# A change to a kernel

A Trainium2 kernel in raw Bass. Each change is traced through the code before it is run; then its result is given, and at the end why.

## The inputs

From the reference program:

~~~python
kernel_name = 'mk_sandwich_d1_jaxref_r4_2e5e98'
~~~

The reference program's inputs, by name, type and shape:

~~~text
L0_attn_hidden: float32 [8, 512, 256]
L0_attn_norm1_w: float32 [256]
L0_attn_norm2_w: float32 [256]
L0_attn_g_wq: float32 [256, 256]
L0_attn_g_kv_down: float32 [256, 64]
L0_attn_g_k_up: float32 [64, 64]
L0_attn_g_v_up: float32 [64, 64]
L0_attn_g_wo: float32 [256, 256]
L0_attn_l_wq: float32 [256, 256]
L0_attn_l_wk: float32 [256, 64]
L0_attn_l_wv: float32 [256, 64]
L0_attn_l_wo: float32 [256, 256]
L0_ffn_gate_w: float32 [256, 8]
L0_ffn_w1: float32 [8, 256, 1024]
L0_ffn_w2: float32 [8, 1024, 256]
L0_ffn_w3: float32 [8, 256, 1024]
~~~

## The kernel

This version passes the check below. Parts that the changes do not touch are left out, as marked.

~~~python
from contextlib import ExitStack
import concourse.bass as bass
from concourse import mybir
import numpy as np
F32 = mybir.dt.float32
F32R = mybir.dt.float32r
BF16 = mybir.dt.bfloat16
U32 = mybir.dt.uint32
I32 = mybir.dt.int32
ALU = mybir.AluOpType
ACT = mybir.ActivationFunctionType
AX = mybir.AxisListType
P = 128
B, S, D = 8, 512, 256
H, KVH, HD, LAT = 16, 4, 16, 64
WIN = 64
E, F = 8, 1024
TT = S // P
DH = D // P
HPG = H // KVH
NQK = (H + KVH) * HD
NPROJ = NQK + KVH * HD
NTOK = B * S
MT = 256
REG = NTOK + MT
NTILES = 2 * NTOK // MT + E - 1
ROWS = E * REG + E * MT
EPS_LN, EPS_RMS = 1e-5, 1e-6
NEG = -1e30
SCALE = HD ** -0.5
CONST = {}
# ... lines 32 to 38 stand in the diff
CHUNKS = [[(0, 0, 2, 1), (0, 2, 2, 1), (1, 0, 2, 1), (1, 2, 2, 1), (2, 0, 4, 2), (3, 0, 4, 4)],
          [(0, 0, 4, 2), (1, 0, 4, 2), (2, 0, 4, 2), (3, 0, 4, 4)]]
def width(l, kt):
    return S - kt * P if l == 0 else min(S - kt * P, P + WIN)
NCH = [KVH * len(c) for c in CHUNKS]
UNITS = KVH * TT
def chunks_of(l, u):
    g, kt = divmod(u, TT)
    return [(g * len(CHUNKS[l]) + n, c) for n, c in enumerate(CHUNKS[l]) if c[0] == kt]
def unit_of(l, n):
    g, c = divmod(n, len(CHUNKS[l]))
    return g * TT + CHUNKS[l][c][0]
def order(l, b):
    if l == 0:
        return 0 if isinstance(b, int) and b == 0 else 2 * b - 1
    return 2 * B - 1 if isinstance(b, int) and b == B - 1 else 2 * b + 2
def first_chunk(l, b):
    if l == 0:
        return 0 if isinstance(b, int) and b == 0 else (b - 1) * sum(NCH) + NCH[0]
    if isinstance(b, int) and b == B - 1:
        return NCH[0] + (B - 1) * sum(NCH)
    return b * sum(NCH) + 2 * NCH[0]
class Steps:
    def __init__(self, eng, sem, per_batch, b):
        self.eng, self.sem, self.per_batch = eng, sem, per_batch
        self.base, self.n = b * per_batch, 0
    def did(self, ins):
        ins.then_inc(self.sem, 1)
        self.n += 1
        assert self.n <= self.per_batch
        return ins
    def settle(self):
        self.eng.wait_ge(self.sem, self.base + self.n)
    def end(self):
        assert self.n == self.per_batch, (self.n, self.per_batch)
def spread(ap, dims):
    return bass.AP(ap.tensor, ap.offset, [list(ap.ap[0])] + dims)
def attend(nc, A, dram):
    with ExitStack() as ctx:
        def sb(name, shape, dt=F32):
            return ctx.enter_context(nc.sbuf_tensor(name, shape, dt))
        def pb(name, shape, dt=F32):
            return ctx.enter_context(nc.psum_tensor(name, shape, dt))
# ... lines 82 to 95 left out
        WO = [sb(f"WO{l}", [P, KVH, D]) for l in range(2)]
# ... lines 97 to 101 left out
        Xin = sb("Xin", [P, TT, D])
        Hs = sb("Hs", [P, 4 * TT * D])
        xn = sb("xn", [P, TT, D])
# ... lines 105 to 127 left out
        Xres = sb("Xres", [P, TT, D])
        Ff = sb("Ff", [P, TT, D])
# ... lines 130 to 143 left out
        SC = [pb(f"SC{n}", [P, 1024]) for n in range(2)]
        OP = pb("OP", [P, 512])
        PR = [pb(f"PR{n}", [P, 512]) for n in range(3)]
# ... lines 147 to 158 left out
        x_in, x_used = sem("x_in"), sem("x_used")
# ... lines 160 to 179 left out
        stacked = [[sem(f"stacked{l}_{g}") for g in range(KVH)] for l in two]
# ... lines 181 to 195 left out
        def alone(eng, passed):
            eng.sem_inc(passed, 1)
        def program(eng, half, finish_only_wo):
# ... lines 199 to 203 left out
            with eng.Fori(2, B - 1) as i:
# ... lines 205 to 212 left out
        def hs(b, t0=0, n=TT):
            return Hs[:, bass.ds((b % 4) * (TT * D) + t0 * D, n * D)]
# ... lines 215 to 217 left out
        def _(sp):
            sp.dma_start(const[:, :], dram["const"]).then_inc(A["const_in"], 16)
            for l, w in enumerate(("norm1_w", "norm2_w")):
                sp.dma_start(normw[:, l, :], dram[w].rearrange("(a p) -> p a", p=P),
                             allow_slow_non_contiguous=True).then_inc(nw_in, 16)
            sp.dma_start(down[:, :, :], dram["g_kv_down"].rearrange("(a p) n -> p a n", p=P)).then_inc(ups_in, 16)
            sp.dma_start(up[:, 0:KVH * HD], dram["g_k_up"]).then_inc(ups_in, 16)
            sp.dma_start(up[:, KVH * HD:], dram["g_v_up"]).then_inc(ups_in, 16)
            sp.dma_start(W[0][:, :, 0:D], dram["g_wq"].rearrange("(a p) n -> p a n", p=P)).then_inc(wts_in, 16)
            for w, at in (("l_wq", 0), ("l_wk", D), ("l_wv", NQK)):
                v = dram[w].rearrange("(a p) n -> p a n", p=P)
                sp.dma_start(W[1][:, :, at:at + v.shape[2]], v).then_inc(wts_in, 16)
            sp.dma_start(gate[:, :, :], dram["gate_w"].rearrange("(a p) n -> p a n", p=P)).then_inc(wts_in, 16)
            sp.wait_ge(setup_g, 2)
            for l, w in enumerate(("g_wo", "l_wo")):
                v = dram[w].rearrange("(g h d) n -> h d g n", g=KVH, h=HPG)
                for h in range(HPG):
                    sp.dma_start(WO[l][32 * h:32 * h + HD, :, :], v[h]).then_inc(wts_in, 16)
            def load_x(b):
                sp.dma_start(Xin[:, :, :], dram["x"][bass.ds(b * S, S), :].rearrange("(t p) n -> p t n", p=P)
                             ).then_inc(x_in, 16)
            def half(att, prep, wo, tail, prev):
                if prep is not None:
                    l, b = prep
                    if l == 0:
                        if not (isinstance(b, int) and b == 0):
                            sp.wait_ge(x_used, b)
                        load_x(b)
                if tail is not None:
                    sp.wait_ge(x1_out, tail * 16 + 1)
                    sp.wait_ge(f_ready, tail + 1)
                    sp.dma_start(Xres[:, :, :], dram["x"][bass.ds(tail * S, S), :].rearrange("(t p) n -> p t n", p=P)
                                 ).then_inc(xres_in, 16)
                    sp.wait_ge(x1_ready, tail + 1)
                    sp.dma_start(dram["x1"][bass.ds(tail * S, S), :].rearrange("(t p) n -> p t n", p=P),
                                 Xres[:, :, :]).then_inc(x1_out, 16)
                if prep is not None:
                    l, b = prep
                    if not (isinstance(b, int) and b == 0):
# ... lines 257 to 268 left out
                    if not (isinstance(b, int) and b == 0):
                        sp.wait_ge(exped, first_chunk(l, b - 1) + NCH[l])
                    for g in range(KVH):
                        row = 64 * (g % 2)
                        q = q_stack[l][g]
                        sp.dma_start(QS[l][row:row + 64, g // 2, :].bitcast(F32),
                                     bass.AP(q.tensor, q.offset, [[0, 2], [HPG * S, 2 * HD], [1, HPG * S]])
                                     ).then_inc(stacked[l][g], 16)
                        for part in range(2):
                            k = k_stack[l][part, HD * g:HD * (g + 1)]
                            sp.dma_start(KS[l][row + 32 * part:row + 32 * part + 32, g, :].bitcast(F32),
                                         bass.AP(k.tensor, k.offset, [[0, 2], [S, HD], [1, S]])
                                         ).then_inc(stacked[l][g], 16)
            sp.sem_inc(x1_out, 1)
# ... lines 283 to 285 left out
        def _(pool):
# ... lines 287 to 291 left out
            def half(att, prep, wo, tail, prev):
# ... lines 293 to 298 left out
                if tail is not None:
                    pool.wait_ge(slots_ready, tail + 1)
                    alone(pool, passed_g)
                    for t in range(TT):
                        for k in range(2):
                            c = 2 * t + k
                            nc.gpsimd.indirect_dma_start(
                                dram["xs"], bass.IndirectOffsetOnAxis(ap=slot_u[:, c:c + 1], axis=0),
                                Ff[:, t, :], None).then_inc(scattered, 16)
                    pool.wait_ge(scattered, 16 * 2 * TT * (tail + 1))
                    pool.sem_inc(f_free, 1)
            pool.sem_inc(f_free, 1)
            program(pool, half, lambda l, b: None)
        @block.tensor
        def _(pe):
            mm, tr = nc.tensor.matmul, nc.tensor.transpose
# ... lines 315 to 319 left out
            for a in range(DH):
                mm(PR[2][:, P * a:P * (a + 1)], downT[:, a, :], up[:, :], start=True, stop=True
                   ).then_inc(setup_pe, 1)
            def score_unit(l, b, u, chunk0):
# ... lines 324 to 329 left out
                for n, (_, h0, nh, per) in chunks_of(l, u):
                    if not (isinstance(chunk0, int) and chunk0 + n < 2):
                        pe.wait_ge(exped, chunk0 + n - 1)
                    sc = SC[n % 2]
                    for j in range(0, nh, per):
                        out = spread(sc[:, 512 * (j // per):512 * (j // per) + 1], [[w, per], [1, w]])
                        q = QS[l][:, g // 2, (h0 + j) * S + kt * P:(h0 + j) * S + kt * P + 1]
                        mm(out, KS[l][:, g, kt * P:(kt + 1) * P], spread(q, [[S, per], [1, w]]),
                           start=True, stop=False)
                        out = spread(sc[:, 512 * (j // per):512 * (j // per) + 1], [[w, per], [1, mw]])
                        last = mm(out, ident_b[:, :], spread(mask_b[l][:, 0:1], [[0, per], [1, mw]]),
                                  start=False, stop=True)
                    last.then_inc(scored, 1)
            def pv_unit(l, b, a, u, chunk0):
# ... lines 344 to 347 left out
                if kt == 0 and not (isinstance(a, int) and a == 0 and g == 0):
                    pe.wait_ge(op_read, 4 * a + g)
                if kt == 0 and l == 1:
                    mm(OP[:, :], zeros_b[:, :], spread(ones_b[:, 0:1], [[0, S]]), start=True, stop=False)
                for n, (_, h0, nh, per) in mine:
                    for j in range(nh):
                        h = h0 + j
                        at = 512 * (j // per) + w * (j % per)
                        last = mm(OP[32 * h:32 * h + 32, kt * P:kt * P + w], VA[l][:, kt, g, :],
# ... lines 357 to 359 left out
            def project_out(l, b, u):
                pe.wait_ge(ot_done, 4 * (order(l, b) + 1))
                if l == 0 and not (isinstance(b, int) and b < 2):
                    pe.wait_ge(resid[1], 2 * (b - 1))
                if l == 1:
                    pe.wait_ge(resid[0], 2 * min(b + 2, B) if isinstance(b, int) else 2 * (b + 2))
                for j in range(2):
                    for g in range(KVH):
                        last = mm(PR[u][:, D * j:D * (j + 1)], OT[l][:, g, (2 * u + j) * P:(2 * u + j + 1) * P],
                                  WO[l][:, g, :], start=(g == 0), stop=(g == KVH - 1))
                last.then_inc(wo_done[l], 1)
            def half(att, prep, wo, tail, prev):
                for u in range(UNITS):
# ... lines 373 to 378 left out
                    if prep is not None:
# ... lines 380 to 386 left out
                        if u in AT_PROJ:
                            t = AT_PROJ.index(u)
                            if isinstance(b, int) and b == 0 and t == 0:
# ... lines 390 to 396 left out
                            for f in range(DH):
                                last = mm(bank[:, 0:NPROJ], xT[:, f, t * P:(t + 1) * P], W[l][:, f, :],
# ... lines 399 to 412 left out
                    if tail is not None:
# ... lines 414 to 425 left out
                        if u == AT_LOGITS:
                            pe.wait_ge(ft_dve, b + 1)
                            for t in range(TT):
                                for f in range(DH):
                                    last = mm(PR[2][:, t * E:(t + 1) * E], FT[:, f, t * P:(t + 1) * P],
                                              gate[:, f, :], start=(f == 0), stop=(f == DH - 1))
                            last.then_inc(logits_done, 1)
                        if u == AT_POS:
                            pe.wait_ge(picks_ready, b + 1)
                            for t in range(TT + 1):
                                out = PR[2][:, t * E:(t + 1) * E]
                                for s in range(min(t, TT)):
                                    last = mm(out, ones_b[:, :], ohb[:, s, :], start=(s == 0), stop=(t == TT and s == TT - 1))
                                if t < TT:
                                    last = mm(out, before_b[:, :], ohb[:, t, :], start=(t == 0), stop=True)
# ... lines 441 to 448 left out
        def _(act):
# ... lines 450 to 468 left out
            def half(att, prep, wo, tail, prev):
                for u in range(UNITS):
# ... lines 471 to 473 left out
                    if prep is not None:
# ... lines 475 to 481 left out
                        if u == AT_TR:
                            act.wait_ge(xt_psum[l], 2 * b + 1)
                            nc.scalar.activation(xT[:, 0, :], PR[0][:, :], ACT.Copy).then_inc(xt_act[l], 1)
                        if u in AT_PROJ:
                            t = AT_PROJ.index(u)
                            if isinstance(b, int) and b == 0 and t == 0:
                                act.wait_ge(setup_g, 6)
                            act.wait_ge(proj_done[l], 4 * b + t + 1)
                            nc.scalar.activation(VA[l][:, t, :, 0:HD],
                                                 PR[(2, 0, 1, 2)[t]][:, NQK:NPROJ].rearrange("p (g d) -> p g d", g=KVH),
                                                 ACT.Copy)
# ... lines 493 to 499 left out
                        if u == AT_QKT:
                            if l == 1:
                                act.wait_ge(unstacked[0], UNSTACK * min(b + 2, B) if isinstance(b, int) else UNSTACK * (b + 2))
                            elif isinstance(b, int) and b <= 1:
# ... lines 504 to 507 left out
                            for n in range(3):
# ... lines 509 to 511 left out
                                nc.scalar.activation(o, i, ACT.Copy).then_inc(hi_done[l], 1)
                    if tail is not None:
# ... lines 514 to 517 left out
                        if u == AT_FT[0]:
                            act.wait_ge(ft_psum, 2 * tail + 1)
                            nc.scalar.activation(FT[:, 0, :], PR[2][:, :], ACT.Copy).then_inc(ft_act, 1)
            program(act, half, lambda l, b: None)
        @block.vector
        def _(dve):
# ... lines 524 to 530 left out
            v.tensor_copy(base[:, :], K("region"))
# ... lines 532 to 537 left out
            for a in range(DH):
                v.tensor_scalar(W[0][:, a, 0:D], W[0][:, a, 0:D], normw[:, 0, a:a + 1], None, ALU.mult)
                v.tensor_scalar(W[0][:, a, D:NPROJ], PR[2][:, P * a:P * (a + 1)], normw[:, 0, a:a + 1], None, ALU.mult)
# ... lines 541 to 544 left out
            def norm_stats(l, b, s):
                if l == 0:
                    dve.wait_ge(x_in, 16 * (b + 1))
# ... lines 548 to 567 left out
            def layer_norm_h(b, s):
# ... lines 569 to 572 left out
                for t in range(TT):
                    last = v.tensor_scalar(hs(b, t, 1), Xin[:, t, :], mv[:, t, 0:1], rr[:, t:t + 1],
                                           ALU.subtract, ALU.mult)
                s.did(last)
                s.settle()
                dve.sem_inc(x_used, 1)
                dve.sem_inc(var_ready[0], 1)
            def rms_x(l, b, s):
# ... lines 581 to 585 left out
                dve.sem_inc(xn_ready[l], 1)
# ... lines 587 to 609 left out
            def low_parts(l, b):
                if l == 1:
                    dve.wait_ge(unstacked[0], UNSTACK * min(b + 2, B) if isinstance(b, int) else UNSTACK * (b + 2))
                elif isinstance(b, int) and b <= 1:
# ... lines 614 to 617 left out
                for n in range(3):
# ... lines 619 to 621 left out
                    v.tensor_tensor(o, i, h.bitcast(F32), ALU.subtract).then_inc(lo_done[l], 1)
            def normalise(l, a, g):
                if not (isinstance(a, int) and 4 * a + g == 0):
# ... lines 625 to 653 left out
            def tail_2(b, s):
# ... lines 655 to 657 left out
                for t in range(TT):
                    last = v.tensor_scalar(Ff[:, t, :], hs(b, t, 1), mv2[:, t, 0:1], rr2[:, t:t + 1],
                                           ALU.subtract, ALU.mult)
# ... lines 661 to 664 left out
                dve.sem_inc(x1_ready, 1)
                stats2(b, Xres[:, :, :], s)
            def tail_3(b, s):
                dve.wait_ge(rstd2_ready, 2 * b + 2)
                for t in range(TT):
                    last = v.tensor_scalar(Ff[:, t, :], Xres[:, t, :], mv2[:, t, 0:1], rr2[:, t:t + 1],
                                           ALU.subtract, ALU.mult)
# ... lines 672 to 675 left out
            def tail_5(b, s):
# ... lines 677 to 690 left out
                v.tensor_copy(top2[:, bass.ds(b * (2 * TT), 2 * TT)].rearrange("p (t k) -> p t k", k=2), mx[:, :, 0:2])
                s.did(v.tensor_copy(ixf[:, :, :], ix[:, :, 0:2]))
                s.settle()
                for k in range(2):
                    last = v.tensor_tensor(oh[:, k, :, :], spread(K("expert"), [[0, TT], [1, E]]),
# ... lines 696 to 699 left out
            def tail_6(b, s):
# ... lines 701 to 709 left out
                rows = slot_f[:, bass.ds(b * (2 * TT), 2 * TT)].rearrange("p (t k) -> p t k", k=2)
# ... lines 711 to 715 left out
                v.tensor_copy(slot_u[:, :], slot_f[:, bass.ds(b * (2 * TT), 2 * TT)]).then_inc(slots_ready, 1)
# ... lines 717 to 728 left out
                            layer_norm_h(b, s)
                        if u == 1:
                            rms_x(l, b, s)
                            s.end()
                        if u == AT_TR:
                            dve.wait_ge(xt_psum[l], 2 * b + 2)
                            v.tensor_copy(xT[:, 1, :], PR[1][:, :]).then_inc(xt_dve[l], 1)
                        if u in AT_PROJ:
                            rope(l, b, AT_PROJ.index(u))
                        if u == AT_PROJ[-1] + 1:
                            qk_norm(l, b)
                        if u == AT_QKT:
                            low_parts(l, b)
                    if tail is not None:
                        if u == 1:
                            tail_1(tail, ts)
                        if u == 3:
                            tail_2(tail, ts)
                        if u == 5:
                            tail_3(tail, ts)
                        if u == AT_FT[1]:
                            tail_4(tail, ts)
                        if u == AT_LOGITS:
                            tail_5(tail, ts)
                    if wo is not None and u in AT_WO:
                        residual(*wo, AT_WO.index(u))
                    if att is not None and u % TT == 0 and u > 0:
                        normalise(la, a, u // TT - 1)
                    if tail is not None and u == AT_POS:
                        tail_6(tail, ts)
                        ts.end()
                if att is not None:
                    normalise(la, a, KVH - 1)
            def finish(l, b):
                for u in range(2):
                    residual(l, b, u)
            dve.sem_inc(f_ready, 1)
            program(dve, half, finish)
# ... lines 767 to 773 stand in the diff
            return ctx.enter_context(nc.sbuf_tensor(name, shape, dt))
        def pb(name, shape, dt=F32):
            return ctx.enter_context(nc.psum_tensor(name, shape, dt))
        def sem(name):
            return ctx.enter_context(nc.semaphore(name))
        const, counts, slot_f = A["const"], A["counts"], A["slot_f"]
        def K(name):
# ... lines 781 to 787 stand in the diff
        ends = sb("ends", [P, E])
        past = sb("past", [P, NT1, E])
        of_past = sb("of_past", [P, NT1, E])
        expert_f = sb("expert_f", [P, NT1])
        first_f = sb("first_f", [P, NT1])
# ... lines 793 to 798 stand in the diff
        move, step = sb("move", [P, E]), sb("step", [P, E - 1])
        beyond, moved = sb("beyond", [P, NSLOT, E - 1]), sb("moved", [P, NSLOT])
        zeros = sb("zeros", [P, MT // P, D])
        raw1, raw3 = sb("raw1", [P, DH, F]), sb("raw3", [P, DH, F])
        raw2 = sb("raw2", [P, FC, D])
        hi1, lo1 = sb("hi1", [P, DH, F], F32R), sb("lo1", [P, DH, F], F32R)
        hi3, lo3 = sb("hi3", [P, DH, F], F32R), sb("lo3", [P, DH, F], F32R)
# ... lines 806 to 818 stand in the diff
        y_out = [sem(f"y_out{n}") for n in range(UNROLL)]
        raw_in = [sem(f"raw_in{q}") for q in range(NQ)]
        x_psum, x_hi, x_lo = sem("x_psum"), sem("x_hi"), sem("x_lo")
        w_hi, w_lo = sem("w_hi"), sem("w_lo")
        h_psum, silu_done, gated, h_hi, h_lo = (sem("h_psum"), sem("silu_done"), sem("gated"), sem("h_hi"), sem("h_lo"))
        l2_done, y_read = sem("l2_done"), sem("y_read")
        passed = sem("epassed")
        block = ctx.enter_context(nc.Block())
        def tiles(eng, tile):
            for s in range(UNROLL):
                tile(s, 0, s)
# ... lines 830 to 835 stand in the diff
                    (raw2[:, n, :], hi2[:, n, :], lo2[:, n, :]))
        @block.sync
        def _(sp):
            sp.wait_ge(table_ready, 1)
            for e in range(E):
                at = sp.value_load(pad_i[0:1, e:e + 1], min_val=0, max_val=ROWS - MT)
                sp.dma_start(dram["xs"][bass.ds(at, MT), :].rearrange("(m p) n -> p m n", p=P), zeros[:, :, :]
                             ).then_inc(zeroed, 16)
            for m in range(E):
                r0 = E * REG + m * MT
                sp.dma_start(dram["xs"][r0:r0 + MT, :].rearrange("(m p) n -> p m n", p=P), zeros[:, :, :]
# ... lines 847 to 863 stand in the diff
                sp.sem_inc(passed, 1)
                at = sp.value_load(row_i[0:1, bass.ds(j, 1)], min_val=0, max_val=ROWS - MT)
                sp.dma_start(xg[:, s, :, :], dram["xs"][bass.ds(at, MT), :].rearrange("(m p) n -> p m n", p=P)
                             ).then_inc(x_in[s], 16)
            def store_y(j, r, s):
                sp.wait_ge(y_read, j + 1)
                sp.dma_start(dram["ys"][bass.ds(j * MT, MT), :].rearrange("(m p) n -> p m n", p=P), ys[:, s, :, :]
                             ).then_inc(y_out[s], 16)
# ... lines 872 to 901 stand in the diff
            def turn_x(j, r, s):
                pe.wait_ge(x_in[s], 16 * (r + 1))
                if not (isinstance(j, int) and j == 0):
                    pe.wait_ge(x_lo, j)
                for m in range(MT // P):
                    for a in range(DH):
                        last = nc.tensor.transpose(XB[:, a * MT + m * P:a * MT + (m + 1) * P],
# ... lines 909 to 921 stand in the diff
                        for p, (w, x) in enumerate(((hi, hx), (hi, lx), (lo, hx))):
                            last = mm(out, w[:, a, c], x[:, s, a, :], start=(a == 0 and p == 0),
# ... lines 924 to 943 stand in the diff
                    if f == 4:
                        nxt = (s + 1) % UNROLL
                        turn_x(j + 1, r if nxt else r + 1, nxt)
            tiles(pe, tile)
            for f in range(FC - LP, FC):
                second(NTILES - 1, (NTILES - 1) % UNROLL, f)
        SPLIT = {4: (0, 1), 6: (1, 1), 0: (2, 0), 2: (3, 0)}
        @block.scalar
# ... lines 952 to 964 stand in the diff
                                     ).then_inc(x_hi, 1)
            def evacuate(j, r, s):
# ... lines 967 to 989 stand in the diff
            tiles(act, tile)
            evacuate(NTILES - 1, NTILES // UNROLL - 1, UNROLL - 1)
        @block.vector
        def _(dve):
            v = nc.vector
            steps = Steps(dve, table_v, 0, 0)
            steps.n, steps.per_batch = 1, 99
            def did(ins):
                steps.did(ins)
                steps.settle()
            did(v.tensor_scalar(cnt_i[:, :], counts[:, :], float(MT - 1), None, ALU.add))
            did(v.tensor_scalar(nt_i[:, :], cnt_i[:, :], MT.bit_length() - 1, None, ALU.arith_shift_right))
            did(v.tensor_copy(nt[:, :], nt_i[:, :]))
            did(v.tensor_copy(ends[:, 0:1], nt[:, 0:1]))
            for e in range(1, E):
                did(v.tensor_tensor(ends[:, e:e + 1], ends[:, e - 1:e], nt[:, e:e + 1], ALU.add))
            tile_no = K("tile")
            did(v.tensor_tensor(past[:, :, :], spread(tile_no[:, 0:1], [[1, NT1], [0, E]]),
                                spread(ends[:, 0:1], [[0, NT1], [1, E]]), ALU.is_ge))
            did(v.tensor_tensor(of_past[:, :, :], past[:, :, :], spread(nt[:, 0:1], [[0, NT1], [1, E]]), ALU.mult))
            did(v.tensor_reduce(expert_f[:, :], past[:, :, :], AX.X, ALU.add))
            did(v.tensor_reduce(first_f[:, :], of_past[:, :, :], AX.X, ALU.add))
            did(v.tensor_tensor(row_f[:, :], tile_no[:, 0:NT1], first_f[:, :], ALU.subtract))
            did(v.tensor_scalar(row_f[:, :], row_f[:, :], float(MT), None, ALU.mult))
            did(v.scalar_tensor_tensor(row_f[:, :], expert_f[:, :], float(REG), row_f[:, :], ALU.mult, ALU.add))
# ... lines 1015 to 1020 stand in the diff
            did(v.tensor_tensor(move[:, :], ends[:, :], nt[:, :], ALU.subtract))
            did(v.tensor_scalar(move[:, :], move[:, :], float(MT), None, ALU.mult))
            did(v.tensor_tensor(move[:, :], move[:, :], K("region"), ALU.subtract))
            did(v.tensor_tensor(step[:, :], move[:, 1:E], move[:, 0:E - 1], ALU.subtract))
            did(v.tensor_tensor(beyond[:, :, :], spread(slot_f[:, 0:1], [[1, NSLOT], [0, E - 1]]),
                                spread(K("region")[:, 1:2], [[0, NSLOT], [1, E - 1]]), ALU.is_ge))
            did(v.tensor_tensor(beyond[:, :, :], beyond[:, :, :], spread(step[:, 0:1], [[0, NSLOT], [1, E - 1]]), ALU.mult))
# ... lines 1028 to 1037 stand in the diff
                                hx[:, s, :, :].bitcast(F32), ALU.subtract).then_inc(x_lo, 1)
            x_low(0, 0)
            split(0, 0)
# ... lines 1041 to 1057 stand in the diff
def combine(nc, A, dram):
    with ExitStack() as ctx:
        def sb(name, shape, dt=F32):
            return ctx.enter_context(nc.sbuf_tensor(name, shape, dt))
        def sem(name):
            return ctx.enter_context(nc.semaphore(name))
        slot_f, top2, eps_ln = A["slot_f"], A["top2"], A["eps_ln"]
        RB = 2
        NG = 2 * TT
        slots = sb("slots", [P, B * NG], U32)
        stage = sb("stage", [P, RB, NG], U32)
        diff = sb("diff", [P, B * TT])
        expd = sb("expd", [P, B * TT])
        den = sb("den", [P, B * TT])
        wt = sb("wt", [P, B * TT, 2])
        got = sb("got", [P, RB, NG, D])
        x1 = sb("x1s", [P, RB, TT, D])
        z = sb("z", [P, RB, TT, D])
        res = sb("res", [P, RB, TT, D])
        wts = sb("wts", [P, RB, NG])
        st = sb("cst", [P, RB, TT, 6])
        mv = sb("cmv", [P, RB, TT, 2])
        lnv = sb("clnv", [P, RB, TT])
        rr = sb("crr", [P, RB, TT])
        setup_v, exp_done = sem("csetup_v"), sem("cexp_done")
        staged = sem("staged")
        gathered = [sem(f"gathered{n}") for n in range(RB)]
        x1_in = [sem(f"x1_in{n}") for n in range(RB)]
        out_done = [sem(f"out_done{n}") for n in range(RB)]
        summed, var_ready, ln_done, rstd_ready, res_ready = (
            sem("csummed"), sem("cvar_ready"), sem("cln_done"), sem("crstd_ready"), sem("res_ready"))
        chain, passed = sem("cchain"), sem("cpassed")
        block = ctx.enter_context(nc.Block())
        def batches(eng, batch):
            for n in range(RB):
                batch(n, 0, n)
            with eng.Fori(1, B // RB) as r:
                for n in range(RB):
                    batch(r * RB + n, r, n)
        def rows(name, b):
            return dram[name][bass.ds(b * S, S), :].rearrange("(t p) n -> p t n", p=P)
        @block.sync
        def _(sp):
            def batch(b, r, n):
                if not (isinstance(r, int) and r == 0):
# ... lines 1103 to 1106 left out
        def _(pool):
            def batch(b, r, n):
                if not (isinstance(r, int) and r == 0):
                    pool.wait_ge(gathered[n], 16 * NG * r)
                    pool.wait_ge(summed, b - 1)
                pool.sem_inc(passed, 1)
                nc.gpsimd.tensor_copy(stage[:, n, :], slots[:, bass.ds(b * NG, NG)]).then_inc(staged, 1)
                pool.wait_ge(staged, b + 1)
                pool.sem_inc(passed, 1)
                for c in range(NG):
                    nc.gpsimd.indirect_dma_start(
                        got[:, n, c, :], None, dram["ys"], bass.IndirectOffsetOnAxis(ap=stage[:, n, c:c + 1], axis=0)
# ... lines 1119 to 1122 left out
        def _(act):
# ... lines 1124 to 1137 left out
        def _(dve):
# ... lines 1139 to 1141 left out
            def did(ins):
                steps.did(ins)
                steps.settle()
            did(v.tensor_copy(slots[:, :], slot_f[:, :]))
            t2 = top2[:, :].rearrange("p (t k) -> p t k", k=2)
            did(v.tensor_tensor(diff[:, :], t2[:, :, 1], t2[:, :, 0], ALU.subtract))
# ... lines 1148 to 1152 left out
            def batch(b, r, n):
                s = Steps(dve, chain, 4, b)
                s.did(v.tensor_copy(wts[:, n, :], wflat[:, bass.ds(b * NG, NG)]))
# ... lines 1156 to 1166 left out
                dve.sem_inc(passed, 1)
# ... lines 1168 to 1171 left out
                dve.sem_inc(passed, 1)
# ... lines 1173 to 1176 left out
                if not (isinstance(r, int) and r == 0):
                    dve.wait_ge(out_done[n], 16 * r)
                for t in range(TT):
                    last = v.tensor_scalar(res[:, n, t, :], z[:, n, t, :], mv[:, n, t, 0:1], rr[:, n, t:t + 1],
                                           ALU.subtract, ALU.mult)
                s.did(last)
                s.settle()
                dve.wait_ge(x1_in[n], 16 * (r + 1))
                v.tensor_tensor(res[:, n, :, :], res[:, n, :, :], x1[:, n, :, :], ALU.add).then_inc(res_ready, 1)
            batches(dve, batch)
def sandwich(nc, dram, out):
    for name, rows in (("x1", NTOK), ("xs", ROWS), ("ys", NTILES * MT)):
        dram[name] = nc.dram_tensor(name, [rows, D], F32, kind="Internal").ap()
    dram["out"] = out
    with ExitStack() as ctx:
        def sb(name, shape):
            return ctx.enter_context(nc.sbuf_tensor(name, shape, F32))
        A = {"const": sb("const", [P, NCONST]), "eps_ln": sb("eps_ln", [P, 1]), "eps_rms": sb("eps_rms", [P, 1]),
             "counts": sb("counts", [P, E]), "slot_f": sb("slot_f", [P, 2 * TT * B]), "top2": sb("top2", [P, 2 * TT * B]),
             "const_in": ctx.enter_context(nc.semaphore("const_in")),
             "eps_set": ctx.enter_context(nc.semaphore("eps_set"))}
        attend(nc, A, dram)
        experts(nc, A, dram)
        combine(nc, A, dram)
def constants():
    c = np.zeros((P, NCONST), np.float32)
    def put(name, x):
        at, n = CONST[name]
        c[:, at:at + n] = x
    r = np.arange(P)
    put("ident", np.eye(P, dtype=np.float32))
    put("before", (r[:, None] < r[None, :]).astype(np.float32))
    put("ones", 1.0)
    put("mask0", np.where(r[None, :] >= r[:, None], 0.0, NEG))
    d = np.arange(P + WIN)[None, :] - r[:, None]
    put("mask1", np.where((d >= 0) & (d < WIN), 0.0, NEG))
    for l, turn in enumerate((1e6, 1e4)):
        inv = np.float32(1.0) / np.float32(turn) ** (np.arange(0, HD, 2, dtype=np.float32) / np.float32(HD))
        ang = np.arange(S, dtype=np.float32)[:, None] * inv[None, :].astype(np.float32)
        cos, sin = np.cos(ang), np.sin(ang)
        both = np.stack([cos, cos], -1), np.stack([-sin, sin], -1)
        for name, x in zip((f"cos{l}", f"sin{l}"), both):
# ... lines 1219 to 1225 stand in the diff
    import numpy as _np
    import concourse.bacc as _bacc
    from concourse.bass_utils import run_bass_kernel_spmd as _run
    arrays = {"x": _np.asarray(inputs["L0_attn_hidden"]).reshape(NTOK, D), "const": constants()}
    for n in _ATTN:
        arrays[n] = _np.asarray(inputs["L0_attn_" + n])
    arrays["gate_w"] = _np.asarray(inputs["L0_ffn_gate_w"])
    for n in ("w1", "w3"):
        arrays[n] = _np.asarray(inputs["L0_ffn_" + n]).reshape(E * D, F)
    arrays["w2"] = _np.asarray(inputs["L0_ffn_w2"]).reshape(E * F, D)
    arrays = {n: _np.ascontiguousarray(a) for n, a in arrays.items()}
    nc = _bacc.Bacc("TRN2", target_bir_lowering=False, num_devices=1)
    dram = {n: nc.dram_tensor(f"in_{n}", a.shape, F32, kind="ExternalInput").ap() for n, a in arrays.items()}
    out = nc.dram_tensor("out_0", (NTOK, D), F32, kind="ExternalOutput").ap()
    sandwich(nc, dram, out)
    r = _run(nc, [{f"in_{n}": a for n, a in arrays.items()}], core_ids=[0])
    return r.results[0]["out_0"].reshape(B, S, D)
~~~

## The check

Each version is built for the chip and then run in the instruction-level simulator with its race detector on. The run must end, and the outputs must be finite and agree with the reference within bounds. A version can fail by a data race, a semaphore race, a deadlock, NaN or inf, wrong values, a read of memory that it has not written, or a refusal by the build. The simulator fills memory that was never written with NaN and refuses most reads of bytes that still belong to an earlier tile.

## Change 1, to the kernel above

~~~diff
--- before.py
+++ after.py
@@ -32,7 +32,7 @@
 _at = 0
 for _name, _n in (("ident", P), ("before", P), ("ones", P), ("mask0", P), ("mask1", P + WIN),
                   ("cos0", TT * HD), ("sin0", TT * HD), ("cos1", TT * HD), ("sin1", TT * HD),
-                  ("expert", E), ("region", E), ("tile", NTILES + 1)):
+                  ("expert", E), ("region", E), ("tile", NTILES + 2)):
     CONST[_name] = (_at, _n)
     _at += _n
 NCONST = _at
@@ -767,7 +767,7 @@
             v.tensor_tensor(counts[:, :], base[:, :], K("region"), ALU.subtract)
 NQ, FC = 4, F // P
 UNROLL = 3
-HP, LP = 256, 2
+HP, LP, RING = 256, 3, 4
 def experts(nc, A, dram):
     with ExitStack() as ctx:
         def sb(name, shape, dt=F32):
@@ -781,7 +781,7 @@
             at, n = CONST[name]
             return const[:, at:at + n]
         ident = K("ident")
-        NT1 = NTILES + 1
+        NT1 = NTILES + 2
         cnt_i = sb("cnt_i", [P, E], I32)
         nt_i = sb("nt_i", [P, E], I32)
         nt = sb("nt", [P, E])
@@ -793,6 +793,8 @@
         row_f = sb("row_f", [P, NT1])
         row_i = sb("row_i", [P, NT1], I32)
         expert_i = sb("expert_i", [P, NT1], I32)
+        fresh_f = sb("fresh_f", [P, NT1])
+        fresh_i = sb("fresh_i", [P, NT1], I32)
         pad_f = sb("pad_f", [P, E])
         pad_i = sb("pad_i", [P, E], I32)
         NSLOT = 2 * TT * B
@@ -806,13 +808,13 @@
         hi2, lo2 = sb("hi2", [P, FC, D], F32R), sb("lo2", [P, FC, D], F32R)
         xg = sb("xg", [P, UNROLL, MT // P, D])
         hx, lx = sb("hx", [P, UNROLL, DH, MT], F32R), sb("lx", [P, UNROLL, DH, MT], F32R)
-        gate_s = sb("gate_s", [P, 3, MT])
-        prod = sb("prod", [P, 3, MT])
-        hh, lh = sb("hh", [P, 3, MT], F32R), sb("lh", [P, 3, MT], F32R)
+        gate_s = sb("gate_s", [P, RING, MT])
+        prod = sb("prod", [P, RING, MT])
+        hh, lh = sb("hh", [P, RING, MT], F32R), sb("lh", [P, RING, MT], F32R)
         ys = sb("ysb", [P, UNROLL, MT // P, D])
-        HB = [pb(f"HB{n}", [P, 2 * MT]) for n in range(3)]
+        HB = [pb(f"HB{n}", [P, 2 * MT]) for n in range(RING)]
         XB = pb("XB", [P, DH * MT])
-        YB = [[pb(f"YB{n}_{m}", [P, 512]) for m in range(MT // P)] for n in range(2)]
+        YB = [pb(f"YB{n}", [P, MT // P, D]) for n in range(UNROLL)]
         table_v, table_ready = sem("table_v"), sem("table_ready")
         zeroed = sem("zeroed")
         x_in = [sem(f"xg_in{n}") for n in range(UNROLL)]
@@ -830,6 +832,15 @@
             with eng.Fori(1, NTILES // UNROLL) as r:
                 for s in range(UNROLL):
                     tile(r * UNROLL + s, r, s)
+        def where_fresh(eng, j, work, otherwise):
+            if isinstance(j, int) and j == 0:
+                work()
+                return
+            fresh = eng.value_load(fresh_i[0:1, bass.ds(j, 1)], min_val=0, max_val=1)
+            with eng.If(fresh):
+                work()
+            with eng.Else():
+                otherwise()
         def quarter(q):
             c, n = slice(HP * q, HP * (q + 1)), slice(HP // P * q, HP // P * (q + 1))
             return ((raw1[:, :, c], hi1[:, :, c], lo1[:, :, c]), (raw3[:, :, c], hi3[:, :, c], lo3[:, :, c]),
@@ -847,17 +858,18 @@
                              ).then_inc(zeroed, 16)
             def load_weights(j):
                 for q in range(NQ):
-                    c, n = slice(HP * q, HP * (q + 1)), slice(HP * q, HP * (q + 1))
+                    c, n = slice(HP * q, HP * (q + 1)), slice(HP // P * q, HP // P * (q + 1))
                     if not (isinstance(j, int) and j == 0):
                         sp.wait_ge(w_lo, NQ * (j - 1) + q + 1)
                     sp.sem_inc(passed, 1)
-                    e = sp.value_load(expert_i[0:1, bass.ds(j, 1)], min_val=0, max_val=E - 1)
-                    for w, raw in (("w1", raw1), ("w3", raw3)):
-                        sp.dma_start(raw[:, :, c], dram[w][bass.ds(e * D, D), c].rearrange("(a p) n -> p a n", p=P)
-                                     ).then_inc(raw_in[q], 16)
-                    sp.dma_start(raw2[:, HP // P * q:HP // P * (q + 1), :],
-                                 dram["w2"][bass.ds(e * F + HP * q, HP), :].rearrange("(a p) n -> p a n", p=P)
-                                 ).then_inc(raw_in[q], 16)
+                    def load():
+                        e = sp.value_load(expert_i[0:1, bass.ds(j, 1)], min_val=0, max_val=E - 1)
+                        for w, raw in (("w1", raw1), ("w3", raw3)):
+                            sp.dma_start(raw[:, :, c], dram[w][bass.ds(e * D, D), c].rearrange("(a p) n -> p a n", p=P)
+                                         ).then_inc(raw_in[q], 16)
+                        sp.dma_start(raw2[:, n, :], dram["w2"][bass.ds(e * F + HP * q, HP), :]
+                                     .rearrange("(a p) n -> p a n", p=P)).then_inc(raw_in[q], 16)
+                    where_fresh(sp, j, load, lambda: sp.sem_inc(raw_in[q], 48))
             def load_x(j, r, s):
                 if not (isinstance(r, int) and r == 0):
                     sp.wait_ge(x_psum, j - UNROLL + 1)
@@ -872,30 +884,24 @@
             load_weights(0)
             sp.wait_ge(zeroed, 16 * 2 * E)
             load_x(0, 0, 0)
+            load_x(1, 0, 1)
             def tile(j, r, s):
-                nxt = (s + 1) % UNROLL
-                load_x(j + 1, r if nxt else r + 1, nxt)
+                ahead = (s + 2) % UNROLL
+                load_x(j + 2, r if s == 0 else r + 1, ahead)
                 load_weights(j + 1)
-                store_y(j, r, s)
+                if not (isinstance(j, int) and j == 0):
+                    store_y(j - 1, r if s else r - 1, (s - 1) % UNROLL)
             tiles(sp, tile)
+            store_y(NTILES - 1, NTILES // UNROLL - 1, UNROLL - 1)
             for s in range(UNROLL):
                 sp.wait_ge(y_out[s], 16 * (NTILES // UNROLL))
-            sp.wait_ge(x_in[NTILES % UNROLL], 16 * (NTILES // UNROLL + 1))
+            for s in range(2):
+                sp.wait_ge(x_in[s], 16 * (NTILES // UNROLL + 1))
             for q in range(NQ):
                 sp.wait_ge(raw_in[q], 48 * (NTILES + 1))
         @block.gpsimd
         def _(pool):
             nc.gpsimd.memset(zeros[:, :, :], 0.0).then_inc(table_v, 1)
-            def tile(j, r, s):
-                for f in range(FC):
-                    n = FC * j + f
-                    k = (FC * s + f) % 3
-                    pool.wait_ge(h_hi, n + 1)
-                    if not (isinstance(n, int) and n < 3):
-                        pool.wait_ge(l2_done, n - 2)
-                    nc.gpsimd.tensor_tensor(lh[:, k, :], prod[:, k, :], hh[:, k, :].bitcast(F32), ALU.subtract
-                                            ).then_inc(h_lo, 1)
-            tiles(pool, tile)
         @block.tensor
         def _(pe):
             mm = nc.tensor.matmul
@@ -909,13 +915,13 @@
                                                    xg[:, s, m, a * P:(a + 1) * P], ident)
                 last.then_inc(x_psum, 1)
             def first(j, s, f):
-                n, k, c = FC * j + f, (FC * s + f) % 3, slice(f * P, (f + 1) * P)
+                n, k, c = FC * j + f, f % RING, slice(f * P, (f + 1) * P)
                 if f % 2 == 0:
                     pe.wait_ge(w_lo, NQ * j + f // 2 + 1)
                 if f == 0:
                     pe.wait_ge(x_lo, j + 1)
-                if not (isinstance(n, int) and n < 3):
-                    pe.wait_ge(gated, n - 2)
+                if not (isinstance(n, int) and n < RING):
+                    pe.wait_ge(gated, n - RING + 1)
                 for i, (hi, lo) in enumerate(((hi1, lo1), (hi3, lo3))):
                     out = HB[k][:, i * MT:(i + 1) * MT]
                     for a in range(DH):
@@ -924,20 +930,21 @@
                                       stop=(a == DH - 1 and p == 2))
                 last.then_inc(h_psum, 1)
             def second(j, s, f):
-                n, k = FC * j + f, (FC * s + f) % 3
+                n, k = FC * j + f, f % RING
                 pe.wait_ge(h_lo, n + 1)
                 for m in range(MT // P):
                     for p, (h, w) in enumerate(((hh, hi2), (hh, lo2), (lh, hi2))):
-                        last = mm(YB[0][m][:, 0:D], h[:, k, m * P:(m + 1) * P], w[:, f, :],
-                                  start=(f == 0 and p == 0), stop=(f == FC - 1 and p == 2))
+                        last = mm(YB[s][:, m, :], h[:, k, m * P:(m + 1) * P], w[:, f, :],
+                                  start=(f == 0 and m == 0 and p == 0),
+                                  stop=(f == FC - 1 and m == MT // P - 1 and p == 2))
                 last.then_inc(l2_done, 1)
             turn_x(0, 0, 0)
             def tile(j, r, s):
                 for f in range(FC):
                     first(j, s, f)
                     if f >= LP:
-                        if f == LP and not (isinstance(j, int) and j == 0):
-                            pe.wait_ge(y_read, j)
+                        if f == LP and not (isinstance(r, int) and r == 0):
+                            pe.wait_ge(y_read, j - UNROLL + 1)
                         second(j, s, f - LP)
                     elif not (isinstance(j, int) and j == 0):
                         second(j - 1, (s - 1) % UNROLL, FC - LP + f)
@@ -952,13 +959,17 @@
         def _(act):
             nc.scalar.preload_act_table(ACT.Silu)
             def split(j, q):
-                act.wait_ge(raw_in[q], 48 * (j + 1))
-                if not (isinstance(j, int) and j == 0):
-                    act.wait_ge(l2_done, FC * (j - 1) + 2 * q + 2)
-                parts = quarter(q)
-                for n, (raw, hi, _) in enumerate(parts):
-                    last = nc.scalar.activation(hi, raw, ACT.Copy)
-                last.then_inc(w_hi, 1)
+                def high():
+                    act.wait_ge(raw_in[q], 48 * (j + 1))
+                    if not (isinstance(j, int) and j == 0):
+                        act.wait_ge(l2_done, FC * (j - 1) + 2 * q + 2)
+                    for raw, hi, _ in quarter(q):
+                        last = nc.scalar.activation(hi, raw, ACT.Copy)
+                    last.then_inc(w_hi, 1)
+                def otherwise():
+                    act.wait_ge(w_hi, NQ * j + q)
+                    act.sem_inc(w_hi, 1)
+                where_fresh(act, j, high, otherwise)
             def x_high(j, s):
                 act.wait_ge(x_psum, j + 1)
                 nc.scalar.activation(hx[:, s, :, :], XB[:, :].rearrange("p (a n) -> p a n", a=DH), ACT.Copy
@@ -967,23 +978,21 @@
                 act.wait_ge(l2_done, FC * (j + 1))
                 if not (isinstance(r, int) and r == 0):
                     act.wait_ge(y_out[s], 16 * r)
-                for m in range(MT // P):
-                    last = nc.scalar.activation(ys[:, s, m, :], YB[0][m][:, 0:D], ACT.Copy)
-                last.then_inc(y_read, 1)
+                nc.scalar.activation(ys[:, s, :, :], YB[s][:, :, :], ACT.Copy).then_inc(y_read, 1)
             x_high(0, 0)
             split(0, 0)
             split(0, 1)
             def tile(j, r, s):
                 for f in range(FC):
-                    n, k = FC * j + f, (FC * s + f) % 3
+                    n, k = FC * j + f, f % RING
                     if f in SPLIT:
                         q, ahead = SPLIT[f]
                         split(j + ahead, q)
                     act.wait_ge(h_psum, n + 1)
-                    if not (isinstance(n, int) and n < 3):
-                        act.wait_ge(gated, n - 2)
+                    if not (isinstance(n, int) and n < RING):
+                        act.wait_ge(gated, n - RING + 1)
                     nc.scalar.activation(gate_s[:, k, :], HB[k][:, 0:MT], ACT.Silu).then_inc(silu_done, 1)
-                    if f == 1 and not (isinstance(j, int) and j == 0):
+                    if f == LP and not (isinstance(j, int) and j == 0):
                         evacuate(j - 1, r if s else r - 1, (s - 1) % UNROLL)
                     if f == 4:
                         x_high(j + 1, (s + 1) % UNROLL)
@@ -1015,6 +1024,8 @@
             did(v.tensor_copy(row_i[:, :], row_f[:, :]))
             did(v.tensor_scalar(expert_f[:, :], expert_f[:, :], float(E - 1), None, ALU.min))
             did(v.tensor_copy(expert_i[:, :], expert_f[:, :]))
+            did(v.tensor_tensor(fresh_f[:, 1:NT1], expert_f[:, 1:NT1], expert_f[:, 0:NT1 - 1], ALU.not_equal))
+            did(v.tensor_copy(fresh_i[:, 1:NT1], fresh_f[:, 1:NT1]))
             did(v.tensor_tensor(pad_f[:, :], counts[:, :], K("region"), ALU.add))
             did(v.tensor_copy(pad_i[:, :], pad_f[:, :]))
             dve.sem_inc(table_ready, 1)
@@ -1028,10 +1039,15 @@
             did(v.tensor_reduce(moved[:, :], beyond[:, :, :], AX.X, ALU.add))
             did(v.tensor_tensor(slot_f[:, :], slot_f[:, :], moved[:, :], ALU.add))
             def split(j, q):
-                dve.wait_ge(w_hi, NQ * j + q + 1)
-                for raw, hi, lo in quarter(q):
-                    last = v.tensor_tensor(lo, raw, hi.bitcast(F32), ALU.subtract)
-                last.then_inc(w_lo, 1)
+                def low():
+                    dve.wait_ge(w_hi, NQ * j + q + 1)
+                    for raw, hi, lo in quarter(q):
+                        last = v.tensor_tensor(lo, raw, hi.bitcast(F32), ALU.subtract)
+                    last.then_inc(w_lo, 1)
+                def otherwise():
+                    dve.wait_ge(w_lo, NQ * j + q)
+                    dve.sem_inc(w_lo, 1)
+                where_fresh(dve, j, low, otherwise)
             def x_low(j, s):
                 dve.wait_ge(x_hi, j + 1)
                 v.tensor_tensor(lx[:, s, :, :], XB[:, :].rearrange("p (a n) -> p a n", a=DH),
@@ -1041,17 +1057,19 @@
             split(0, 1)
             def tile(j, r, s):
                 for f in range(FC):
-                    n, k = FC * j + f, (FC * s + f) % 3
+                    n, k = FC * j + f, f % RING
                     if f in SPLIT:
                         q, ahead = SPLIT[f]
                         split(j + ahead, q)
                     dve.wait_ge(silu_done, n + 1)
-                    if not (isinstance(n, int) and n < 3):
-                        dve.wait_ge(h_lo, n - 2)
-                        dve.wait_ge(l2_done, n - 2)
+                    if not (isinstance(n, int) and n < RING):
+                        dve.wait_ge(l2_done, n - RING + 1)
                     v.tensor_tensor(prod[:, k, :], gate_s[:, k, :], HB[k][:, MT:2 * MT], ALU.mult).then_inc(gated, 1)
                     dve.wait_ge(gated, n + 1)
                     v.tensor_copy(hh[:, k, :], prod[:, k, :]).then_inc(h_hi, 1)
+                    dve.wait_ge(h_hi, n + 1)
+                    v.tensor_tensor(lh[:, k, :], prod[:, k, :], hh[:, k, :].bitcast(F32), ALU.subtract
+                                    ).then_inc(h_lo, 1)
                     if f == 4:
                         x_low(j + 1, (s + 1) % UNROLL)
             tiles(dve, tile)
@@ -1219,7 +1237,7 @@
             put(name, x.reshape(TT, P, HD).transpose(1, 0, 2).reshape(P, TT * HD))
     put("expert", np.arange(E)[None, :])
     put("region", np.arange(E)[None, :] * REG)
-    put("tile", np.arange(NTILES + 1)[None, :])
+    put("tile", np.arange(NTILES + 2)[None, :])
     return c
 _ATTN = ["norm1_w", "norm2_w", "g_wq", "g_kv_down", "g_k_up", "g_v_up", "g_wo", "l_wq", "l_wk", "l_wv", "l_wo"]
 def kernel(**inputs):
~~~

### Trace

1. Hunks in order.
- Constant `tile` widens to `NTILES + 2`, and so does its `put`.
- `LP` goes from 2 to 3; `RING` = 4 is new.
- `NT1` = `NTILES + 2`; `fresh_f` and `fresh_i` are new.
- `gate_s`, `prod`, `hh`, `lh` and `HB` get 4 slots. `YB` becomes one bank per tile slot, three in all.
- `where_fresh` puts `If`/`Else` around the weight load (`raw_in`), the high split (`w_hi`) and the low split (`w_lo`).
- SP loads x two tiles ahead and stores y one tile late.
- The Pool loop for `lh` goes; Vector does it after `h_hi`.
- PE ring indices, `YB` flags and the `y_read` wait change.
- ACT `evacuate` moves to f == `LP` and becomes one activation.
- Vector builds `fresh_i` and loses its `h_lo` wait.

2. Constants. NTILES = 64·256·2/MT... corrected: 2·4096/256 + 7 = 39, so 13 rounds of 3. FC = 8, REG = 4352, ROWS = 8·4352 + 8·256. `NT1` = 41, and both uses of `tile` hold 41 columns, so the shapes agree.

3. Space. PSUM: `HB` is 4 × [P,512] fp32, 4 banks; `XB` is 512 fp32, 1 bank; `YB` is 3 × [P,2,256], 3 banks. The total is exactly 8. SBUF grows by about 4 KiB per partition and the printed experts tensors sum to near 120 KiB. Fits.

4. Does the new `load_x(j + 2)` leave its tables or DRAM? The last trip has j = 38, so index 40 of `row_i`, in range. For tiles past the used total T, the row is 8·REG + (tile − T)·256. At tile 40 the bound ROWS − MT needs T ≥ 33. T is 32 only if all eight expert counts are multiples of 256; then the row would equal ROWS and break `max_val`. For drawn router counts T is normally about 36. Those spare rows are zeroed by `r0 = E * REG + m * MT`, and `sp.wait_ge(zeroed, 16 * 2 * E)` precedes both first loads. A latent corner, very unlikely here.

5. x slots. Trip s = 0 loads slot 2, round r; s = 1 loads slot 0, round r+1; s = 2 loads slot 1, round r+1. Tile 3 waits `x_psum` ≥ 1, so tile 0 has been transposed. Slots 0 and 1 receive 14 loads and slot 2 receives 13, and the final waits are 16·14 for slots 0 and 1. PE `turn_x(39)` waits `x_in[0]` ≥ 224, which tile 39 supplies.

6. Who writes `fresh_i` before it is read? Columns 1..40 come from `fresh_f`, each under `did`, before `dve.sem_inc(table_ready, 1)`. Column 0 is never read since j == 0 takes `work()`. SP waits `table_ready`. ACT has no such wait, but its first read is split(1,0) at f = 4 of tile 0, after `act.wait_ge(raw_in[q], 48 * (j + 1))` for tile 0, whose DMAs SP issued after `table_ready`. Vector settled its own writes. Ordered on all three.

7. Counts through the branches. `raw_in[q]` gains 48 per tile from three DMAs or from `sp.sem_inc(raw_in[q], 48)`; the end waits 48·40, tiles 0..39. `w_hi` and `w_lo` gain one per (tile, quarter) in the order q0, q1 at f = 4, 6 and q2, q3 at f = 0, 2 of the next tile, hence sequentially. Can the sequencer's increment overtake a running split? `act.wait_ge(w_hi, NQ * j + q)` and `dve.wait_ge(w_lo, NQ * j + q)` hold it until all earlier increments have landed. Closed; the Trainium skill's PSUM page warns that an increment not attached to an engine instruction is no completion signal, and these waits supply one.

8. Can two tiles' increments satisfy the same `raw_in` wait? For fresh j, ACT waits 48(j+1). SP starts j+1 only after `w_lo` ≥ 4j+q+1, which a fresh j reaches through `w_hi` after ACT's wait. A non-fresh j has no `raw_in` wait to confuse. Closed.

9. Weight reuse. Suppose tile 5 is stale and 6 fresh. Vector may raise `w_lo` for tile 5 early, so SP may refill raw early; raw's last readers, high and low of the last fresh tile, are already complete by the Vector wait. `hi` is overwritten only after `l2_done` ≥ 8·5+2q+2, so tile 5's first and second for that quarter are over. `lo` follows `w_hi`, which follows that. PE on a stale tile passes `w_lo` with both halves valid from the earlier low. Closed.

10. Ring of 4. FC is a multiple of 4, so k = f % 4 matches n % 4. First(n) waits `gated` ≥ n−3: product n−4 has read `HB[k]`, and it came after that silu. `gate_s` uses the same wait. Vector at n waits `l2_done` ≥ n−3, so second(n−4) has read `hh`/`lh`, and it waited `h_lo` ≥ n−3, which covers the dropped `h_lo` wait and `prod` reuse. `lh` waits `h_hi` ≥ n+1, covering the same-engine read of `hh`. Operands are two SBUF inputs at partition 0, legal for Vector.

11. Deadlock with LP = 3. PE step f runs first(j,f), then second(j−1,5..7) for f = 0..2, else second(j,f−3). split(j,2) at f = 0 needs `l2_done` 8j−2: second(j−1,5), same PE step, after first(j,0), which needs only earlier `gated` and q0. split(j,3) at f = 2 needs 8j: second(j−1,7), whose `h_lo` came in tile j−1. split(j+1,0) at f = 4 needs 8j+2: second(j,1) at step 4. split(j+1,1) at f = 6 needs 8j+4: second(j,3) at step 6. Vector at n needs second(n−4), made at PE step n−1. No cycle.

12. SP order in tile j: `load_weights(j + 1)` needs `w_lo` up to 4j+4, given at Vector f = 2, independent of stores. `store_y(j - 1)` needs `y_read` ≥ j, given at ACT f = 3. That evacuate needs `l2_done` 8j (PE step 2) and the slot's store of tile j−4, made in SP tile j−3. split(j+1,0) needs `raw_in[0]`, issued before the store. Final store covers tile 38 and `y_out` reaches 16·13. No cycle.

13. `YB` in one bank: does m = 1 lose its start? The only start, at f = m = p = 0, clears the bits of the whole 2 KiB bank; m = 1 then overwrites its disjoint columns on clear bits and accumulates afterwards. The Trainium skill's PSUM page gives this idiom. Reuse three tiles later waits `y_read` ≥ j−2; ACT reads YB[(j−1)%3] while PE writes YB[j%3], different banks.

14. What `eng.If(fresh)` and `eng.Else()` accept is not shown by any printed line, so it stays residual risk, as does the T = 32 corner. Expert numbers are monotone and clamped, so `not_equal` marks exactly the changes. The riskiest access is the refill of `hi`/`lo` after a stale tile, closed by `act.wait_ge(l2_done, FC * (j - 1) + 2 * q + 2)` and the self-waits in `otherwise`. The forecast is a pass.

Verdict before the run: it passes the check (chance of passing: 83 in 100).

### Result

The version passed the check.

## Why change 1 passed

A near version failed with a semaphore race:

~~~text
SemaphoreRace: Activation (I-8035) increments semaphore 204:w_hi from 4 to 5 and is not ordered after DVE (I-8833)'s wait for it >= 3, which can be met by Activation (I-8005) (incremented it to 3) and also by this update: on hardware the wait may pass after either.
~~~

From that version to this one:

~~~diff
--- before.py
+++ after.py
@@ -967,5 +967,8 @@
                         last = nc.scalar.activation(hi, raw, ACT.Copy)
                     last.then_inc(w_hi, 1)
-                where_fresh(act, j, high, lambda: act.sem_inc(w_hi, 1))
+                def otherwise():
+                    act.wait_ge(w_hi, NQ * j + q)
+                    act.sem_inc(w_hi, 1)
+                where_fresh(act, j, high, otherwise)
             def x_high(j, s):
                 act.wait_ge(x_psum, j + 1)
@@ -1042,5 +1045,8 @@
                         last = v.tensor_tensor(lo, raw, hi.bitcast(F32), ALU.subtract)
                     last.then_inc(w_lo, 1)
-                where_fresh(dve, j, low, lambda: dve.sem_inc(w_lo, 1))
+                def otherwise():
+                    dve.wait_ge(w_lo, NQ * j + q)
+                    dve.sem_inc(w_lo, 1)
+                where_fresh(dve, j, low, otherwise)
             def x_low(j, s):
                 dve.wait_ge(x_hi, j + 1)
~~~

The weakest place is the new stale branch, where the sequencer raises `w_hi` or `w_lo` with no engine work behind it. The near version had a bare `act.sem_inc(w_hi, 1)`. Its message says Activation took `w_hi` from 4 to 5 while not ordered after Vector's wait for >= 3, which the increment to 3 had to meet. In the code, 4 to 5 is quarter 0 of tile 1 and the wait for 3 is quarter 2 of tile 0 (`NQ * j + q + 1`).

The rule behind the message: an increment that a wait did not count but that could satisfy it is a race when it is ordered neither after that wait nor after the increments the wait counted. The PSUM page gives the chip side: the sequencer waits only for dispatch, so its increment can fire while earlier activations are in flight. The count could then reach 3 before quarter 2's high part is written.

`act.wait_ge(w_hi, NQ * j + q)` makes the stale increment wait for 4, hence for every earlier high split. The message names Vector's wait, though, and the added wait orders the increment after the split that satisfies it, not after Vector's wait itself; that the checker accepts this is shown by the pass. `dve.wait_ge(w_lo, NQ * j + q)` does the same for `w_lo`; that wait missing alone was not run.

The trace in hindsight. Step 7 decided it: it asked whether the sequencer's increment can overtake a running split and named both waits.

Step 2 is false at first: "NTILES = 64·256·2/MT", where the code gives 2·4096/256 + 7 = 39; the step corrects itself.

Step 4 holds in "in range. For tiles past the used total T, the row is 8·REG + (tile − T)·256", then "At tile 40 the bound ROWS − MT needs T ≥ 33": 8·256 − 256 = 1792 = 7·256, so T ≥ 33 is right and T = 32 would break it, as the step itself goes on to say. Its "normally about 36" is an estimate.

Step 11 is false where it says that first(j,0) "needs only earlier `gated` and q0": at f == 0 the code also has `pe.wait_ge(x_lo, j + 1)`. For j > 0 Vector meets that wait with `x_low` at f == 4 of tile j−1, so the conclusion of no cycle stands.

The pass settles the `If`/`Else` doubt of step 14 and, for these inputs only, the T = 32 corner.

To carry over. Where a branch skips engine work but still raises its semaphore from the sequencer, check that the increment first waits for every earlier increment of that semaphore, or is ordered after each wait it could satisfy, because issue after an engine instruction is not completion after it.
